# A change to a kernel

A Trainium2 kernel in raw Bass. Each change is traced through the code before it is run; then its result is given, and at the end why.

## The inputs

From the reference program:

~~~python
kernel_name = 'mk_seq_preln_d2_jaxref_r8_991cf0'
~~~

The reference program's inputs, by name, type and shape:

~~~text
L0_attn_x: float32 [1, 2048, 128]
L0_attn_in_proj_w: float32 [128, 512]
L0_attn_conv_w: float32 [256, 1, 4]
L0_attn_conv_b: float32 [256]
L0_attn_x_proj_w: float32 [256, 33]
L0_attn_dt_w: float32 [1, 256]
L0_attn_dt_b: float32 [256]
L0_attn_A_log: float32 [256, 16]
L0_attn_D_param: float32 [256]
L0_attn_out_proj_w: float32 [256, 128]
L0_ffn_shared_w1: float32 [512, 128]
L0_ffn_shared_w2: float32 [128, 512]
L0_ffn_experts_w1: float32 [8, 512, 128]
L0_ffn_experts_w2: float32 [8, 128, 512]
L0_ffn_gate_w: float32 [8, 128]
L1_attn_Wq_w: float32 [128, 128]
L1_attn_Wq_b: float32 [128]
L1_attn_Wk_w: float32 [128, 128]
L1_attn_Wk_b: float32 [128]
L1_attn_Wv_w: float32 [128, 128]
L1_attn_Wv_b: float32 [128]
L1_attn_convq_w: float32 [128, 128, 3]
L1_attn_convq_b: float32 [128]
L1_attn_convk_w: float32 [128, 128, 3]
L1_attn_convk_b: float32 [128]
L1_attn_qproj_w: float32 [128, 256]
L1_attn_qproj_b: float32 [128]
L1_attn_kproj_w: float32 [128, 256]
L1_attn_kproj_b: float32 [128]
L1_attn_tau1_w: float32 [256, 1, 3]
L1_attn_tau1_b: float32 [256]
L1_attn_tau2_w: float32 [16, 256, 1]
L1_attn_tau2_b: float32 [16]
L1_attn_del1_w: float32 [256, 1, 3]
L1_attn_del1_b: float32 [256]
L1_attn_del2_w: float32 [16, 256, 1]
L1_attn_del2_b: float32 [16]
L1_attn_out_w: float32 [128, 128]
L1_attn_out_b: float32 [128]
L1_ffn_W1: float32 [8, 128, 512]
L1_ffn_b1: float32 [8, 512]
L1_ffn_W2: float32 [8, 512, 128]
L1_ffn_b2: float32 [8, 128]
~~~

## The kernel

This version passes the check below. Parts that the changes do not touch are left out, as marked.

~~~python
from contextlib import ExitStack
import concourse.bass as bass
import numpy as np
from concourse import mybir
ALU = mybir.AluOpType
ACT = mybir.ActivationFunctionType
AX = mybir.AxisListType
F32 = mybir.dt.float32
BF16 = mybir.dt.bfloat16
T = 2048
NB = T // 128
NH = 16
NG = 16
C = 512
# ... lines 15 to 24 left out
    def wait_ge(self, sem, value):
        if value > self.past.get(sem.name, 0):
            self.past[sem.name] = value
            self.e.wait_ge(sem, value)
# ... lines 29 to 300 left out
def build(nc, A, out):
    with ExitStack() as ctx:
        S = Signals(nc, ctx)
        def sb(name, shape, dt=F32, stack=ctx):
            return stack.enter_context(nc.sbuf_tensor(name, shape, dt))
        PS = ctx.enter_context(nc.psum_tensor("PS", [128, 8, 512], F32))
        def bank(i):
            return PS[:, i, :]
        x_tok = sb("x_tok", [128, NB, 128])
# ... lines 310 to 312 left out
        cst = sb("cst", [128, 6])
# ... lines 314 to 329 left out
        D = sb("D", [128, 15360])
# ... lines 331 to 342 left out
        with ExitStack() as ph:
            def sa(name, shape, dt=F32):
                return sb(name, shape, dt, ph)
            w_in = D2[:, 6144:6656]
            w_cv = D2[:, 6656:7680].rearrange("p (j n) -> p j n", j=4)
# ... lines 348 to 351 left out
            w_db = sa("w_db", [128, 2])
# ... lines 353 to 356 left out
            Am = sa("Am", [128, 32])
# ... lines 358 to 369 left out
            U = [sa("U0", [128, 2, C])] + [pairs(D2[:, 1024 * i:1024 * i + 1024]) for i in range(2)]
            ZS = [sa("ZS0", [128, 2, C])] + [pairs(D2[:, 2048 + 1024 * i:3072 + 1024 * i]) for i in range(2)]
            DL = [pairs(D[:, 1024 * i:1024 * i + 1024]) for i in range(2)]
            DU = [pairs(D[:, 2048 + 1024 * i:3072 + 1024 * i]) for i in range(2)]
# ... lines 374 to 382 left out
            GO = [sa(f"GO{i}", [128, C])[:, :] for i in range(2)]
            FO = sa("FO", [128, C])
            SQ = [sa(f"SQ{i}", [128, C])[:, :] for i in range(2)]
            pp2, yy2, vv2 = (pp_, GO[0]), (yy, GO[1]), (vv[:, :], FO[:, :])
# ... lines 387 to 414 left out
            T1 = aa[:, 6656:11300].rearrange("p (e c) -> p e c", e=9)
            T2 = D2[:, 1920:7680].rearrange("p (e c) -> p e c", e=9)
            own0 = sa("own0", [128, 2184])
            own = [own0[:, :]] + [D[:, 2184 * i:2184 * i + 2184] for i in range(2)]
            HB3 = [D[:, 4368 + 512 * x:4880 + 512 * x] for x in range(5)]
            Ys = [D[:, 9728 + 128 * b:9856 + 128 * b] for b in range(BLOCKS)]
            YA = D[:, 8192:9728].rearrange("p (b d) -> p b d", b=SORTED_TOKENS)
            b2raw = D2[:, 0:1152].rearrange("p (e d) -> p e d", e=9)
            xnA = D2[:, 0:1536].rearrange("p (b d) -> p b d", b=SORTED_TOKENS)
            staged = [D2[:, 512 * i:512 * i + 512].rearrange("p (b d) -> p b d", b=4) for i in range(2)]
            def columns(b):
                return XN[:, 128 * b:128 * b + 128] if b < 12 else D2[:, 128 * b - 512:128 * b - 384]
            xs = nc.dram_tensor("xs", [128 * BLOCKS, 128], F32, kind="Internal").ap()
            ys = nc.dram_tensor("ys", [128 * BLOCKS, 128], F32, kind="Internal").ap()
            OH = sa("OH", [128, SORTED_TOKENS + 1, 8], BF16)[:, :, :]
            below = sa("below", [128, 128], BF16)[:, :]
            ones = sa("all1", [128, 128], BF16)[:, :]
            one8 = sa("one8", [128, 8])[:, :]
            bks = sa("bks", [128, BLOCKS])[:, :]
            RK = sa("RK", [128, SORTED_TOKENS + 1, 8])[:, :, :]
            nb = sa("nb", [128, 4, 8])
            RO = sa("RO", [128, SORTED_TOKENS, 8])[:, :, :]
            cb = sa("cb", [128, BLOCKS, 7])[:, :, :]
            place = sa("place", [128, SORTED_TOKENS])[:, :]
            placeI = sa("placeI", [128, SORTED_TOKENS], mybir.dt.uint32)[:, :]
            chosen = sa("chosen", [128, BLOCKS])[:, :]
            chosenI = sa("chosenI", [128, BLOCKS], mybir.dt.int32)[:, :]
            gh = nc.dram_tensor("gh", [8, 512], F32, kind="Internal").ap()
            HG = aa[:, 0:4096].rearrange("p (x t) -> p x t", x=8)
            HO = [aa[:, 4096 + 512 * x:4608 + 512 * x] for x in range(2)]
            HA = aa[:, 5120:5632]
            ov = out.rearrange("o (b p) d -> p (o b) d", p=128)
        def flat(v):
            return v.rearrange("p g c -> p (g c)")
# ... lines 449 to 455 stand in the diff
        def q_rows(qc):
            return 16 * 12 * (1 + qc // 2)
        def max_banks(m):
            return PS[:, 3 + 2 * (m % 2):5 + 2 * (m % 2), :]
        def freed(m):
            return S(f"m_free{m % 2}"), m // 2 + 1
        K_BANK = (7, 2, 2, 2)
        SUM_BANK = (6, 6, 6, 3)
        def down_bank(tc, x):
            return bank(6 if tc < 3 else 0 if x % 2 else 3)
        SORT_TABLES = 58 + BLOCKS
        def normed(c):
            return max(5 + c, 6)
        def tensor_program(e):
            w = Waits(e)
            def transposes(bk, xn, done):
                for b in range(4):
                    t = e.transpose(bank(bk)[:, b * 128:(b + 1) * 128], xn[:, b, :], ident[:, :])
                t.then_inc(done, 1)
            def start():
                w.wait_ge(S("const"), 2)
                w.wait_ge(S("p_xn"), 4)
                transposes(7, xn1, S("p_tp"))
                for g in range(2):
                    w.wait_ge(S("taps"), 1)
                    w.wait_ge(S("p_ln"), 1)
                    for back in range(4):
                        t = e.matmul(bank(7 - g)[:, back:C], w_cv[:, 3 - back, 128 * g:128 * g + 128],
                                     XN[:, 0:C - back], start=(back == 0), stop=(back == 3))
                    t.then_inc(S("p_mm_x"), 1)
                for g in range(2):
                    e.matmul(bank(5 - g), w_in[:, 256 + 128 * g:384 + 128 * g], XN[:, 0:C], start=True,
                             stop=True).then_inc(S("p_mm_z"), 1)
                for g in range(2):
                    w.wait_ge(S("p_u"), g + 1)
                    t = e.matmul(bank(3)[0:33, :], w_xp[:, g, :], U[0][:, g, :], start=(g == 0), stop=(g == 1))
                t.then_inc(S("p_mm_row"), 1)
                for g in range(2):
                    w.wait_ge(S("p_row"), 1)
                    e.matmul(bank(7 - g), w_dt[32:33, 128 * g:128 * g + 128], row[32:33, :], start=True,
                             stop=True).then_inc(S("p_mm_dt"), 1)
            def prolog(tc):
                ts = slice(512 * tc, 512 * tc + 512)
                Ux = U[tc % 3]
                yield from idle(4)
                w.wait_ge(S("p_xn"), 4 * tc + 4)
                w.wait_ge(S("p_dl"), 2 * tc)
                transposes(7, xn1, S("p_tp"))
                yield
                for g in range(2):
                    gs = slice(128 * g, 128 * g + 128)
                    w.wait_ge(S("p_ln"), tc + 1)
                    w.wait_ge(S("p_u"), 2 * tc + g)
                    for back in range(4):
                        t = e.matmul(bank(7), w_cv[:, 3 - back, gs], XN[:, 512 * tc - back:512 * tc - back + C],
# ... lines 511 to 513 left out
                for g in range(2):
                    if g:
                        w.wait_ge(S("p_z"), 2 * tc + 1)
                    else:
                        w.wait_ge(S("p_u"), 2 * tc + 2)
                    e.matmul(bank(7), w_in[:, 256 + 128 * g:384 + 128 * g], XN[:, ts], start=True, stop=True).then_inc(
# ... lines 520 to 522 left out
                for g in range(2):
                    w.wait_ge(S("p_u"), 2 * tc + g + 1)
# ... lines 525 to 528 left out
                for g in range(2):
# ... lines 530 to 532 left out
                    e.matmul(bank(7), w_dt[32:33, 128 * g:128 * g + 128], row[32:33, :], start=True,
                             stop=True).then_inc(S("p_mm_dt"), 1)
                    yield
                yield from idle(29)
            def sums(k):
                tc, n = divmod(k, 16)
                for g in range(2):
# ... lines 540 to 544 left out
                    if n == 1:
                        w.wait_ge(S("p_u"), 2 * tc + 2)
                        w.wait_ge(S("tables"), 10)
                        e.matmul(bank(g), skip[:, g, :], U[tc % 3][:, g, :], start=False, stop=False)
            def epilog(tc):
                Ux = U[tc % 3]
# ... lines 551 to 562 left out
                w.wait_ge(S("d_ffn"), W_FFN)
# ... lines 564 to 627 left out
            def later(tc):
# ... lines 629 to 631 left out
                w.wait_ge(S("p_dl"), 8)
# ... lines 633 to 636 left out
            def combine():
                for i, (cn, pn, wn) in enumerate((("convq", "qproj", "Wq"), ("convk", "kproj", "Wk"))):
                    w.wait_ge(S("p_dl"), 8)
                    w.wait_ge(S("c_bias"), 4 * i)
                    w.wait_ge(S("d_att"), W_ATT)
# ... lines 642 to 658 left out
            def made(c):
                w.wait_ge(S("p_ln"), normed(c))
                w.wait_ge(S("d_att"), W_ATT)
# ... lines 662 to 732 left out
            def early(u):
                b, pair, c = early_unit(u)
                landed(*range(c + 1))
                w.wait_ge(S("p_dl"), 8)
# ... lines 737 to 845 left out
            def ranks(m):
# ... lines 847 to 850 left out
                for b in range(SORTED_TOKENS):
                    n = SORTED_TOKENS - b
                    t = e.matmul(to[:, 8 * b + 8:].rearrange("p (b x) -> p b x", b=n), ones,
                                 OH[:, b:b + 1, :].to_broadcast([128, n, 8]), start=False, stop=(n == 1))
# ... lines 855 to 888 left out
                to = take_exp(s)
                w.wait_ge(S("d_exp"), W_EXPERTS)
                w.wait_ge(*freed(slot["flip"]))
                e.matmul(to, T1[:, x, 128 * j:128 * j + 128], XN[:, 1536:2048], start=True, stop=True).then_inc(
                    S("e_full"), 1)
                slot["hid", UNITS + i] = s + 1
            def down(d):
                x, j = divmod(d, 4)
                w.wait_ge(S("e_free"), slot["hid", UNITS + d])
                if x >= 2:
                    w.wait_ge(S("x_gated"), x - 1)
                else:
                    w.wait_ge(S("x_out"), BLOCKS)
                e.matmul(bank(4 + 2 * (x % 2)), T2[:, x, 128 * j:128 * j + 128], HB3[(UNITS + d) % 5], start=(j == 0),
                         stop=(j == 3)).then_inc(S("x_full"), 1)
            def fold(q, m):
                to = take_max(m)
                w.wait_ge(S("x_sum"), 7)
                for b in range(4):
                    t = e.transpose(to[:, 0, 128 * b:128 * b + 128], HA[:, 128 * b:128 * b + 128], ident[:, :])
                t.then_inc(S("m_full"), 1)
            attention_order(ATT_IDLE | dict(maxima=maxima, finish=finish, score=score, pv=pv, turn=turn,
                                            heads=heads, project=project, flip=flip, gates=gates, ranks=ranks,
                                            column=column, sorted_up=sorted_up, sorted_down=sorted_down, up=up,
                                            down=down, fold=fold))
        def scalar_program(e):
            w = Waits(e)
            def scaled(i, tc, xn, st, pre):
                w.wait_ge(S(pre + "_shift"), i + 1)
                w.wait_ge(S(pre + "_tp"), i)
                for b in range(4):
                    e.activation(xn[:, b, :], x_tok[:, 4 * tc + b, :], ACT.Identity, bias=shift[:, st + b:st + b + 1],
                                 scale=rstd[:, st + b:st + b + 1]).then_inc(S(pre + "_xn"), 1)
            def start():
# ... lines 923 to 928 stand in the diff
                    e.activation(U[0][:, g, :], bank(7 - g), ACT.Silu, bias=w_cb[:, g:g + 1]).then_inc(S("p_u"), 1)
                for g in range(2):
                    w.wait_ge(S("p_mm_z"), g + 1)
                    e.activation(ZS[0][:, g, :], bank(5 - g), ACT.Silu).then_inc(S("p_z"), 1)
                w.wait_ge(S("p_mm_row"), 1)
                e.activation(row[0:33, :], bank(3)[0:33, :], ACT.Copy).then_inc(S("p_row"), 1)
                e.activation(Am[:, :], w_al[:, :, :].rearrange("p g n -> p (g n)"), ACT.Exp).then_inc(S("Am"), 1)
                w.wait_ge(S("Am"), 1)
                e.mul(Am[:, :], Am[:, :], -1.0).then_inc(S("Am"), 1)
                for g in range(2):
                    w.wait_ge(S("p_mm_dt"), g + 1)
# ... lines 940 to 946 stand in the diff
                        w.wait_ge(S("const"), 8)
                        w.wait_ge(S("s_exp"), g + 1)
                        w.wait_ge(S("s_vv"), g + 1)
                        w.wait_ge(S("s_sq"), n - 2)
                        e.activation(SQ[g], yy2[g], ACT.Square, bias=cst[:, 2 * r:2 * r + 1]).then_inc(S("s_sq"), 1)
                        w.wait_ge(S("s_sq"), n + 1)
                        if r:
                            w.wait_ge(S("s_pp"), 2 * r + g - 1)
                        e.activation(bank(7 - g), SQ[g], ACT.Square, bias=cst[:, 2 * r + 1:2 * r + 2]).then_inc(
                            S("s_sq"), 1)
            def prolog(tc):
                Ux, Zx = U[tc % 3], ZS[tc % 3]
                yield from idle(3)
                scaled(tc, tc, xn1, 4 * (tc % 2), "p")
                yield
                w.wait_ge(S("p_tp"), tc + 1)
                e.activation(XN[:, 512 * tc:512 * tc + 512], bank(7), ACT.Copy).then_inc(S("p_ln"), 1)
                yield
                for g in range(2):
                    w.wait_ge(S("p_mm_x"), 2 * tc + g + 1)
                    w.wait_ge(S("mm_out"), tc - 2)
                    e.activation(Ux[:, g, :], bank(7), ACT.Silu, bias=w_cb[:, g:g + 1]).then_inc(S("p_u"), 1)
                    yield
                for g in range(2):
                    w.wait_ge(S("p_mm_z"), 2 * tc + g + 1)
                    w.wait_ge(S("y"), 2 * (tc - 2))
                    e.activation(Zx[:, g, :], bank(7), ACT.Silu).then_inc(S("p_z"), 1)
                    yield
                yield
                w.wait_ge(S("p_mm_row"), tc + 1)
                w.wait_ge(S("p_mm_dt"), 2 * tc)
                w.wait_ge(S("d_bc"), 16 * tc)
                e.activation(row[0:33, :], bank(7)[0:33, :], ACT.Copy).then_inc(S("p_row"), 1)
                yield
                yield
                for g in range(2):
                    n, i = 2 * tc + g, 2 * tc + g - 2
                    w.wait_ge(S("p_mm_dt"), n + 1)
                    w.wait_ge(S("p_dl"), 2 * tc)
                    e.activation(vp[g], bank(7), ACT.Relu, bias=w_db[:, g:g + 1]).then_inc(S("p_vv"), 1)
                    e.activation(ey[g], bank(7), ACT.Abs, bias=w_db[:, g:g + 1]).then_inc(S("p_spa"), 1)
# ... lines 988 to 990 left out
                for g in range(2):
# ... lines 992 to 994 left out
                    w.wait_ge(S("p_dl"), 2 * tc + g)
                    for r in range(3):
                        n = 6 * i + 2 * r
                        w.wait_ge(S("p_sq"), n)
                        e.activation(SQ[r % 2], ey[g], ACT.Square, bias=cst[:, 2 * r:2 * r + 1]).then_inc(S("p_sq"), 1)
                        w.wait_ge(S("p_sq"), n + 1)
                        e.activation(SQ[r % 2] if r else bank(7), SQ[r % 2], ACT.Square,
                                     bias=cst[:, 2 * r + 1:2 * r + 2]).then_inc(S("p_sq"), 1)
                        yield from idle(2)
                    yield from idle(3)
            def rows(k):
                tc, n = divmod(k, 16)
                for g in range(2):
                    c = 16 * g + n
                    w.wait_ge(S("Am"), 2)
                    w.wait_ge(S("p_dl"), 2 * tc + g + 1)
                    w.wait_ge(S("sX"), 2 * (k - 2))
                    e.activation(ab[k % 3][:, g, :], DL[tc % 2][:, g, :], ACT.Exp, scale=Am[:, c:c + 1]).then_inc(
# ... lines 1013 to 1030 left out
            def ffn(tc):
                for n in range(36):
# ... lines 1033 to 1035 left out
                    e.activation(HB1[i % 6], bank(4 + i % 2), ACT.Silu).then_inc(S("hid"), 1)
# ... lines 1037 to 1060 left out
            def conv(c, i, to, to_last, done):
                a, b = RANGE[c]
                n = min(b - a, C)
                if c == 0:
                    e.activation(C3[i][:, 0:1], bank(to)[:, 0:1], ACT.Identity, bias=ends[:, 2 * i:2 * i + 1])
                elif c == 3:
                    e.activation(C3[i][:, C:C + 1], bank(to_last)[:, 0:1], ACT.Identity,
                                 bias=ends[:, 2 * i + 1:2 * i + 2])
                o = 0 if c else 1
                e.activation(C3[i][:, o:n], bank(to)[:, o:n], ACT.Identity, bias=cols[:, 4 + i:5 + i]).then_inc(
                    S(done), 1)
            def gate(c, out_, M, bias, to, to_last, done):
                a, b = RANGE[c]
                n = min(b - a, C)
                if c == 3:
                    e.activation(out_[:, C:C + 1], bank(to_last)[0:M, 0:1], ACT.Sigmoid, bias=bias)
                e.activation(out_[:, 0:n], bank(to)[0:M, 0:n], ACT.Sigmoid, bias=bias).then_inc(S(done), 1)
# ... lines 1078 to 1134 left out
                    e.activation(Pt[K % 3][:, c:c + 512], bank((s + hh) % 3), ACT.Exp).then_inc(S("e_free"), 1)
            def heads(q, m):
                w.wait_ge(S("m_full"), m + 1)
                e.activation(att, max_banks(m)[:, 0, :], ACT.Copy).then_inc(freed(m)[0], 1)
            def flip(q, m):
                w.wait_ge(S("m_full"), m + 1)
                e.activation(XN[:, 512 * q:512 * q + 512], max_banks(m)[:, 0, :], ACT.Copy).then_inc(freed(m)[0], 1)
            def gates(q, m):
                w.wait_ge(S("m_full"), m + 1)
                e.activation(gT[:, :], max_banks(m)[0:8, 0, :], ACT.Copy, scale=0.5).then_inc(freed(m)[0], 1)
            def ranks(m):
                w.wait_ge(S("m_full"), m + 1)
                e.activation(RK.rearrange("p b x -> p (b x)"), max_banks(m)[:, 0, 0:8 * SORTED_TOKENS + 8],
                             ACT.Copy).then_inc(freed(m)[0], 1)
            def sorted_up(u, s):
                b, x = divmod(u, 2)
                w.wait_ge(S("e_full"), s + 1)
                if u >= 5:
                    w.wait_ge(S("x_full"), u - 4)
                for j in range(4):
                    c = 516 * x + 512 + j
                    t = e.activation(HB3[u % 5][:, 128 * j:128 * j + 128], bank(s % 3)[:, 128 * j:128 * j + 128],
                                     ACT.Relu, bias=own[b % 3][:, c:c + 1])
                t.then_inc(S("e_free"), 1)
            def up(i, s):
                x, j = divmod(i, 4)
                w.wait_ge(S("e_full"), s + 1)
                w.wait_ge(S("x_full"), UNITS + i - 4)
                e.activation(HB3[(UNITS + i) % 5], bank(s % 3), ACT.Relu, bias=T1[:, x, 512 + j:513 + j]).then_inc(
                    S("e_free"), 1)
            slot = {}
            attention_order(ATT_IDLE | dict(finish=finish, score=score, evac=evac, turn=turn, heads=heads, flip=flip,
                                            gates=gates, ranks=ranks, sorted_up=sorted_up, up=up))
        def vector_program(e):
# ... lines 1169 to 1179 stand in the diff
                yield
                w.wait_ge(S(pre + "_st"), 8 * i + 4)
                for b in range(4):
# ... lines 1183 to 1190 stand in the diff
                            w.wait_ge(S("s_pp"), 2 * r + g - 1)
                        w.wait_ge(S("s_sq"), 4 * r + 2 * g + 2)
                        e.scalar_tensor_tensor(out=pp2[g], in0=bank(7 - g), scalar=more, in1=pp2[g] if r else yy2[g],
                                               op0=ALU.add, op1=ALU.mult).then_inc(S("s_pp"), 1)
                for g in range(2):
                    w.wait_ge(S("s_pp"), 5 + g)
# ... lines 1197 to 1204 stand in the diff
                    i = 2 * tc + g - 2
                    if g:
                        yield from idle(2)
                    for r, (_, _, more) in enumerate(QUARTICS):
                        yield
                        if r:
                            w.wait_ge(S("p_pp"), 3 * i + r)
                        else:
                            w.wait_ge(S("p_dl"), i + 2)
                        w.wait_ge(S("p_sq"), 6 * i + 2 * r + 2)
                        e.scalar_tensor_tensor(out=bank(7), in0=SQ[r % 2] if r else bank(7), scalar=more,
                                               in1=bank(7) if r else ey[g], op0=ALU.add, op1=ALU.mult).then_inc(S("p_pp"), 1)
                        yield
                    w.wait_ge(S("p_pp"), 3 * i + 3)
                    w.wait_ge(S("p_vv"), i + 1)
                    w.wait_ge(S("a"), 32 * (tc - 1))
                    e.scalar_tensor_tensor(out=Dx[:, g, :], in0=bank(7), scalar=LEAD, in1=vp[g], op0=ALU.mult,
                                           op1=ALU.add).then_inc(S("p_dl"), 1)
                    yield
            def scanP(k, g):
                w.wait_ge(S("clamp"), k + 1)
                w.wait_ge(S("starts"), 1)
                w.wait_ge(S("sX"), 2 * k + g)
                e.tensor_tensor_scan(out=bank(3), data0=bank(2), data1=ab[k % 3][:, g, :], initial=0.0, op0=ALU.max,
                                     op1=ALU.mult).then_inc(S("sP"), 1)
            def mulW(k, g):
                w.wait_ge(S("sP"), 2 * k + g + 1)
                w.wait_ge(S("wB"), k + 1)
                e.scalar_tensor_tensor(out=bank(3), in0=bank(3), scalar=1.0, in1=wb[k % 4][:, g, :], op0=ALU.min,
                                       op1=ALU.mult).then_inc(S("mW"), 1)
            def scanX(k, g):
                tc, n = divmod(k, 16)
                w.wait_ge(S("mW"), 2 * k + g + 1)
                w.wait_ge(S("hl"), max(k - 15, min(k - 1, 48)))
                w.wait_ge(S("xC"), k - 1)
                e.tensor_tensor_scan(out=pb[k % 2][:, g, :], data0=ab[k % 3][:, g, :], data1=bank(3),
                                     initial=hl[:, 16 * g + n:16 * g + n + 1] if tc else 0.0, op0=ALU.mult,
                                     op1=ALU.add).then_inc(S("sX"), 1)
            def collect(tc):
                Ux, Zx = U[tc % 3], ZS[tc % 3]
                for g in range(2):
                    w.wait_ge(S("mm_sum"), 2 * (16 * tc + 15) + g + 1)
                    w.wait_ge(S("p_du"), 2 * tc + g + 1)
                    w.wait_ge(S("p_z"), 2 * tc + 2)
                    e.scalar_tensor_tensor(out=Ux[:, g, :], in0=bank(g), scalar=1.0, in1=Zx[:, g, :], op0=ALU.mult,
                                           op1=ALU.mult).then_inc(S("y"), 1)
            def epilog(tc):
                yield from idle(4)
                xs = x_tok[:, 4 * tc:4 * tc + 4, :].rearrange("p b d -> p (b d)")
# ... lines 1254 to 1259 left out
            def gates(tc):
# ... lines 1261 to 1263 left out
                def bc(v):
                    return v.unsqueeze(2).to_broadcast([128, 4, 8])
                def first_max(n, mv_, onehot):
# ... lines 1267 to 1271 left out
                    e.tensor_tensor(tmp, tmp, rank[:, :, :], ALU.mult).then_inc(S("gt"), 1)
# ... lines 1273 to 1280 left out
                e.scalar_tensor_tensor(out=lg, in0=oh[:, :, :], scalar=-3.0e38, in1=lg, op0=ALU.mult,
# ... lines 1282 to 1293 left out
                e.tensor_tensor(mx[:, 2, :], mx[:, 2, :], mx[:, 3, :], ALU.mult).then_inc(S("gt"), 1)
                e.tensor_tensor(oh[:, :, :], oh[:, :, :], bc(mx[:, 3, :]), ALU.mult).then_inc(S("gt"), 1)
                w.wait_ge(S("gt"), n + 15)
                e.tensor_tensor(second, second, bc(mx[:, 2, :]), ALU.mult).then_inc(S("gt"), 1)
# ... lines 1298 to 1301 left out
            def gate_expert(tc, x):
# ... lines 1303 to 1306 left out
                e.scalar_tensor_tensor(out=GO[x % 2], in0=down_bank(tc, x), scalar=1.0, in1=GB[n % 3], op0=ALU.mult,
                                       op1=ALU.mult).then_inc(S("gated"), 1)
            def ffn(tc):
# ... lines 1310 to 1321 left out
                xs = x_tok[:, 4 * tc:4 * tc + 4, :].rearrange("p b d -> p (b d)")
# ... lines 1323 to 1325 left out
            def later(tc):
                w.wait_ge(S("x_ffn"), tc + 1)
                w.wait_ge(S("p_dl"), 8)
                yield from norm(4 + tc, tc, 4 * (tc % 2), "p")
            def combine():
                for i, (cn, pn) in enumerate((("convq", "qproj"), ("convk", "kproj"))):
                    bias = cols[:, 4 + i:5 + i]
# ... lines 1333 to 1337 left out
                    e.tensor_tensor(bias, bias, bank(7)[:, 400:401], ALU.add).then_inc(S("c_bias"), 1)
                    w.wait_ge(S("c_bias"), 4 * i + 1)
                    e.tensor_tensor(bias, bias, bank(7)[:, 401:402], ALU.add).then_inc(S("c_bias"), 1)
                    w.wait_ge(S("c_bias"), 4 * i + 2)
                    for x in range(2):
                        e.tensor_tensor(ends[:, 2 * i + x:2 * i + x + 1], bias, bank(7)[:, 402 + x:403 + x],
# ... lines 1344 to 1356 left out
            def taps(c, g):
# ... lines 1358 to 1361 left out
                w.wait_ge(S("d_att"), W_ATT)
                w.wait_ge(S("edge"), 2)
                e.tensor_scalar(t, xnT[:, a:b], t1w[:, 1, g, 0:1], t1w[:, 1, g, 3:4], ALU.mult, ALU.add).then_inc(
                    S("t1"), 1)
                for j in (1, 2):
                    w.wait_ge(S("t1"), base + j)
                    e.scalar_tensor_tensor(out=t, in0=xnT[:, a + j:b + j], scalar=t1w[:, 1, g, j:j + 1], in1=t,
                                           op0=ALU.mult, op1=ALU.add).then_inc(S("t1"), 1)
            def kside(c):
                a, b = RANGE[c]
                w.wait_ge(S("mm_gate_d"), c)
                taps(c, 0)
                yield
                taps(c, 1)
# ... lines 1376 to 1381 left out
            def qside(c):
# ... lines 1383 to 1394 left out
                e.scalar_tensor_tensor(out=C3[0][:, 0:n], in0=C3[0][:, 0:n], scalar=float(8.0 ** -0.5),
                                       in1=tauC[:, 0:n], op0=ALU.mult, op1=ALU.mult).then_inc(S("q_tau"), 1)
# ... lines 1397 to 1451 left out
            def turn(G, m):
# ... lines 1453 to 1461 left out
                e.tensor_tensor(at[:, :, 32 * hg:32 * hg + 32].rearrange("p b (h r) -> p b h r", h=4), v7[:, :, :, 0:8],
                                rv.to_broadcast([128, 4, 4, 8]), ALU.mult).then_inc(freed(m)[0], 1)
            def project(q, m):
                xs = x_tok[:, 4 * q:4 * q + 4, :]
# ... lines 1466 to 1471 left out
            def choose(q):
# ... lines 1473 to 1478 left out
                def count(dst, src, x0, x1, n):
                    x = x1 - x0
                    w.wait_ge(S("h_cnt"), n)
                    e.tensor_tensor(ck[:, :, 0:x], src.unsqueeze(2).to_broadcast([128, 4, x]), kk[:, :, x0:x1],
# ... lines 1483 to 1488 left out
                e.scalar_tensor_tensor(out=tr, in0=b_, scalar=-8.0, in1=a_, op0=ALU.mult, op1=ALU.add).then_inc(
                    S("h_cnt"), 1)
                w.wait_ge(S("h_cnt"), n + 6)
                if q < 3:
                    e.tensor_tensor(OH[:, 4 * q:4 * q + 4, :], eA[:, 0, :, :], tr.unsqueeze(2).to_broadcast([128, 4, 8]),
                                    ALU.is_equal).then_inc(S("h_gate"), 1)
                    return
                e.tensor_tensor(G2[:, :, :, :], eA[:, :, :, :],
                                tr.unsqueeze(1).unsqueeze(3).to_broadcast([128, 2, 4, 8]), ALU.is_equal).then_inc(
# ... lines 1498 to 1502 left out
            def sorting():
# ... lines 1504 to 1507 left out
                e.tensor_scalar(n1_, RK[:, SORTED_TOKENS, :], 1.0 / 128, 0.498, ALU.mult, ALU.add).then_inc(done, 1)
# ... lines 1509 to 1516 left out
                e.tensor_tensor_scan(out=incl, data0=one8, data1=n1_, initial=0.0, op0=ALU.mult, op1=ALU.add).then_inc(
# ... lines 1518 to 1523 left out
                e.scalar_tensor_tensor(out=RO, in0=base.unsqueeze(1).to_broadcast([128, SORTED_TOKENS, 8]), scalar=128.0,
                                       in1=RK[:, 0:SORTED_TOKENS, :], op0=ALU.mult, op1=ALU.add).then_inc(done, 1)
                yield
                w.wait_ge(done, 6)
                e.tensor_tensor(RO, RO, OH[:, 0:SORTED_TOKENS, :], ALU.mult).then_inc(done, 1)
# ... lines 1529 to 1532 left out
                e.tensor_tensor(cb, bks.unsqueeze(2).to_broadcast([128, BLOCKS, 7]),
                                incl[:, 0:7].unsqueeze(1).to_broadcast([128, BLOCKS, 7]), ALU.is_ge).then_inc(done, 1)
# ... lines 1535 to 1564 left out
            def sorted_down(u):
# ... lines 1566 to 1570 left out
                e.scalar_tensor_tensor(out=Ys[b], in0=bank(4 + 2 * (b % 2))[:, 0:128], scalar=0.5,
                                       in1=own[b % 3][:, 1544:1672], op0=ALU.mult, op1=ALU.add).then_inc(S("x_out"), 1)
            def added(q):
                xs_ = x_tok[:, 4 * q:4 * q + 4, :]
                w.wait_ge(S("d_ya"), 16 * SORTED_TOKENS)
                e.tensor_tensor(xs_, xs_, YA[:, 4 * q:4 * q + 4, :], ALU.add).then_inc(S("added"), 1)
            def down(d):
# ... lines 1578 to 1584 left out
                e.scalar_tensor_tensor(out=HO[x % 2] if x else HA, in0=bank(4 + 2 * (x % 2)),
                                       scalar=h_b2[:, x:x + 1], in1=HG[:, x, :], op0=ALU.add,
                                       op1=ALU.mult).then_inc(S("x_gated"), 1)
# ... lines 1588 to 1591 left out
            def fold(q, m):
                xs_ = x_tok[:, 4 * q:4 * q + 4, :].rearrange("p b d -> p (b d)")
                w.wait_ge(S("m_full"), m + 1)
                e.tensor_tensor(xs_, xs_, max_banks(m)[:, 0, :], ALU.add).then_inc(freed(m)[0], 1)
            attention_order(ATT_IDLE | dict(maxima=maxima, finish=finish, turn=turn, project=project, choose=choose,
                                            ranks=ranks, places=lambda: pull(places), column=column, pick=pick,
                                            score=score, sorted_down=sorted_down, added=added, down=down, fold=fold))
        def gpsimd_program(e):
            w = Waits(e)
            e.memset(ident[:, :], 0.0).then_inc(S("const"), 1)
            w.wait_ge(S("const"), 1)
            e.affine_select(out=ident[:, :], in_=ident[:, :], compare_op=ALU.not_equal, fill=1.0, base=0,
                            pattern=[[-1, 128]], channel_multiplier=1).then_inc(S("const"), 1)
            for i, shifts in enumerate(QUARTICS):
                for j in range(2):
                    e.memset(cst[:, 2 * i + j:2 * i + j + 1], shifts[j]).then_inc(S("const"), 1)
            e.memset(mhalf[:, :], -0.5).then_inc(S("const"), 1)
            e.memset(starts[:, :], 0.0).then_inc(S("const"), 1)
            w.wait_ge(S("const"), 10)
            e.memset(starts[:, 0:C:32], E20).then_inc(S("const"), 1)
            def power(i, st, pre, each=3):
                n = each * i
                w.wait_ge(S(pre + "_st"), 8 * i + 8)
                e.tensor_scalar(rstd[:, st:st + 4], mv[:, st:st + 4, 1], 1e-5, None, ALU.add).then_inc(
                    S(pre + "_pw"), 1)
                if each == 3:
                    e.tensor_scalar(shift[:, st:st + 4], mv[:, st:st + 4, 0], -1.0, None, ALU.mult).then_inc(
                        S(pre + "_pw"), 1)
                w.wait_ge(S(pre + "_pw"), n + each - 1)
                e.tensor_tensor(rstd[:, st:st + 4], rstd[:, st:st + 4], mhalf[:, 0:4], ALU.pow).then_inc(
                    S(pre + "_pw"), 1)
                if each == 3:
                    w.wait_ge(S(pre + "_pw"), n + 3)
                    e.tensor_tensor(shift[:, st:st + 4], shift[:, st:st + 4], rstd[:, st:st + 4], ALU.mult).then_inc(
                        S(pre + "_shift"), 1)
            def start():
                power(0, 0, "p")
                for x in range(8):
                    e.memset(rank[:, :, x], 8.0 - x).then_inc(S("tables"), 1)
# ... lines 1631 to 1640 stand in the diff
                yield from idle(13)
                for g in range(2):
                    yield from idle(8)
                    w.wait_ge(S("p_dl"), 2 * tc + g + 1)
                    w.wait_ge(S("p_u"), 2 * tc + g + 1)
                    w.wait_ge(S("wB"), 16 * (tc - 1))
                    e.tensor_tensor(DU[tc % 2][:, g, :], DL[tc % 2][:, g, :], U[tc % 3][:, g, :], ALU.mult).then_inc(
                        S("p_du"), 1)
                    yield
            def mulB(k):
                tc = k // 16
                w.wait_ge(S(f"d_B{k % 3}"), 16 * (k // 3 + 1))
                w.wait_ge(S("mm_sum"), 2 * (k - 3))
                w.wait_ge(S("p_du"), 2 * tc + 2)
                e.tensor_tensor(wb[k % 4], DU[tc % 2][:, :, :], Bb[k % 3].unsqueeze(1).to_broadcast([128, 2, C]),
                                ALU.mult).then_inc(S("wB"), 1)
            def mulC(k):
                tc, n = divmod(k, 16)
                w.wait_ge(S("sX"), 2 * k + 2)
                w.wait_ge(S(f"d_C{k % 3}"), 16 * (k // 3 + 1))
                e.tensor_tensor(wb[k % 4], pb[k % 2], Cb[k % 3].unsqueeze(1).to_broadcast([128, 2, C]),
                                ALU.mult).then_inc(S("xC"), 1)
                if tc < 3:
                    e.tensor_copy(hl[:, :].rearrange("p (g n) -> p g n", g=2)[:, :, n:n + 1],
                                  pb[k % 2][:, :, C - 1:C]).then_inc(S("hl"), 1)
            def clamp(k):
                a = flat(ab[k % 3])
                w.wait_ge(S("a"), 2 * k + 2)
                e.tensor_scalar(a, a, 1.0, 1e-8, ALU.min, ALU.max).then_inc(S("clamp"), 1)
            def epilog(tc):
                yield from idle(6)
                power(tc, 8 + 4 * (tc % 2), "e")
                yield from idle(4 + ready(tc))
            def ffn(tc):
                def add(x):
# ... lines 1676 to 1717 left out
            def tside(c):
                a, b = RANGE[c]
                n = b - a
                def taps(g):
# ... lines 1722 to 1724 left out
                    w.wait_ge(S("d_att"), W_ATT)
# ... lines 1726 to 1728 left out
                    e.tensor_scalar(t, xnT[:, a:b], t1w[:, 0, g, 0:1], t1w[:, 0, g, 3:4], ALU.mult, ALU.add).then_inc(
                        S("t2"), 1)
                    for j in (1, 2):
                        w.wait_ge(S("t2"), base + 2 * j - 1)
                        e.tensor_scalar(m, xnT[:, a + j:b + j], t1w[:, 0, g, j:j + 1], None, ALU.mult).then_inc(S("t2"), 1)
                        w.wait_ge(S("t2"), base + 2 * j)
                        e.tensor_tensor(t, t, m, ALU.add).then_inc(S("t2"), 1)
                taps(0)
                yield
                taps(1)
# ... lines 1739 to 1766 left out
            def turn(G, m):
                if G:
                    return
                for q in range(4):
                    xs = x_tok[:, 4 * q:4 * q + 4, :]
                    e.tensor_tensor(xs, xs, bb[:, 1:2, :].to_broadcast([128, 4, 128]), ALU.add).then_inc(S("x_bias"), 1)
# ... lines 1773 to 1787 left out
            def weights(x):
# ... lines 1789 to 1793 left out
                e.tensor_scalar(T2[:, 0:8, 512:640], T2[:, 0:8, 512:640], 0.5, None, ALU.mult).then_inc(S("b2s"), 1)
            def project(q, m):
                power(q, 4 * q, "h", 2)
                w.wait_ge(S("h_pw"), 2 * q + 2)
                w.wait_ge(S("h_st"), 8 * q + 8)
                if q < 3:
                    w.wait_ge(S("b2s"), 1)
                    xn = xnA[:, 4 * q:4 * q + 4, :]
                else:
                    w.wait_ge(S("d_exp"), W_EXPERTS)
                    xn = xn4[:, :, :]
                for b in range(4):
                    e.tensor_scalar(xn[:, b, :], x_tok[:, 4 * q + b, :], mv[:, 4 * q + b, 0:1],
                                    rstd[:, 4 * q + b:4 * q + b + 1], ALU.subtract, ALU.mult).then_inc(S("h_xn"), 1)
            def scatter(b):
                w.wait_ge(S("place"), PLACED)
                w.wait_ge(S("d_exp"), W_EXPERTS)
                w.wait_ge(S("h_xn"), 12)
                e.indirect_dma_start(xs, bass.IndirectOffsetOnAxis(placeI[:, b:b + 1], 0), xnA[:, b, :], None).then_inc(
                    S("d_xs"), 16)
            def score(G, kb, n, s):
                slot["last score"] = s + 2
            def pick(b):
                w.wait_ge(S("place"), CHOSEN)
                w.wait_ge(S("d_exp"), W_EXPERTS)
                w.wait_ge(S("b2s"), 2)
                if b in (1, 2):
                    w.wait_ge(S("e_full"), slot["last score"])
                elif b:
                    w.wait_ge(S("x_out"), b - 2)
                x = e.value_load(chosenI[0:1, b:b + 1], min_val=0, max_val=7)
                e.tensor_copy(own[b % 3][:, 1032:2184], D2[:, bass.ds(x * 640 + 1920, 1152)]).then_inc(S("own2"), 1)
            def gather(b):
                w.wait_ge(S("d_ys"), 16 * BLOCKS)
                w.wait_ge(S("e_full"), slot["last score"])
                e.indirect_dma_start(YA[:, b, :], None, ys, bass.IndirectOffsetOnAxis(placeI[:, b:b + 1], 0)).then_inc(
                    S("d_ya"), 16)
            slot = {}
            attention_order(ATT_IDLE | dict(finish=finish, turn=turn, project=project, weights=weights, scatter=scatter,
# ... lines 1833 to 1841 stand in the diff
            e.dma_start(w_dt[32:33, :], A["L0_attn_dt_w"]).then_inc(S("d_scan"), 16)
# ... lines 1843 to 1848 stand in the diff
            e.dma_start(f_g[:, :], A["L0_ffn_gate_w"]).then_inc(S("d_ffn"), 16)
            e.dma_start(f_w1[:, 0, :], A["L0_ffn_shared_w1"]).then_inc(S("d_ffn"), 16)
            e.dma_start(f_w1[:, 1:9, :], A["L0_ffn_experts_w1"].rearrange("e d h -> d e h")).then_inc(S("d_ffn"), 16)
            e.dma_start(f_w2[:, 0, :, :], A["L0_ffn_shared_w2"].rearrange("(k p) d -> p k d", p=128)).then_inc(
                S("d_ffn"), 16)
            for x in range(8):
                e.dma_start(f_w2[:, 1 + x, :, :], A["L0_ffn_experts_w2"][x].rearrange("(k p) d -> p k d",
                                                                                     p=128)).then_inc(S("d_ffn"), 16)
            for nm_ in ("Wq", "Wk", "Wv", "out"):
                e.dma_start(W[nm_][:, :], A[f"L1_attn_{nm_}_w"]).then_inc(S("d_att"), 16)
            for nm_ in ("convq", "convk"):
                e.dma_start(W[nm_][:, :, :], A[f"L1_attn_{nm_}_w"]).then_inc(S("d_att"), 16)
            for nm_ in ("qproj", "kproj"):
                e.dma_start(W[nm_][:, :, :], A[f"L1_attn_{nm_}_w"].rearrange("(g p) n -> p g n", p=128)).then_inc(
                    S("d_att"), 16)
            e.dma_start(cols[:, :], A["cols"]).then_inc(S("d_att"), 16)
            e.dma_start(t1w[:, :, :, :], A["t1w"]).then_inc(S("d_att"), 16)
            e.dma_start(t2w[:, :, :], A["L1_attn_tau2_w"].rearrange("(p g) n -> p g n", g=2)).then_inc(S("d_att"), 16)
            e.dma_start(d2w[:, :, :], A["L1_attn_del2_w"].rearrange("(p g) n -> p g n", g=2)).then_inc(S("d_att"), 16)
            e.dma_start(bb[:, 0, :], A["L1_attn_Wv_b"].partition_broadcast(128)).then_inc(S("d_att"), 16)
            e.dma_start(bb[:, 1, :], A["L1_attn_out_b"].partition_broadcast(128)).then_inc(S("d_att"), 16)
            def start():
                w.wait_ge(S("p_row"), 1)
                e.dma_start(bc[0], row[0:32, :]).then_inc(S("d_bc"), 16)
            def prolog(tc):
                yield from idle(10)
                w.wait_ge(S("p_row"), tc + 1)
                e.dma_start(bc[tc], row[0:32, :]).then_inc(S("d_bc"), 16)
                yield from idle(25)
            def rows(k):
                tc, n = divmod(k, 16)
                w.wait_ge(S("d_bc"), 16 * (tc + 1))
                w.wait_ge(S("wB"), k - 2)
                e.dma_start(Bb[k % 3], bc[tc, n, :].partition_broadcast(128)).then_inc(S(f"d_B{k % 3}"), 16)
                w.wait_ge(S("xC"), k - 2)
                e.dma_start(Cb[k % 3], bc[tc, 16 + n, :].partition_broadcast(128)).then_inc(S(f"d_C{k % 3}"), 16)
# ... lines 1885 to 1889 left out
            def ffn(tc):
                def gate_row(x):
# ... lines 1892 to 1897 left out
                    e.dma_start(GB[n % 3], gd[tc, x - 1, :].partition_broadcast(128)).then_inc(S(f"d_G{n % 3}"), 16)
# ... lines 1899 to 1955 left out
            e.dma_start(b2raw[:, 0:8, :], A["b2_rows"].partition_broadcast(128)).then_inc(S("d_exp"), 16)
            e.dma_start(b2raw[:, 8, :], A["b2_rows"][0].partition_broadcast(128)).then_inc(S("d_exp"), 16)
            e.dma_start(h_b2[:, :], A["L1_ffn_b2"]).then_inc(S("d_exp"), 16)
# ... lines 1959 to 1970 left out
            def weights(x):
                e.dma_start(T1[:, x, 0:512], A["L1_ffn_W1"][x % 8]).then_inc(S("d_exp"), 16)
                e.dma_start(T1[:, x, 512:516], A["L1_ffn_b1"][:, x % 8, :]).then_inc(S("d_exp"), 16)
                e.dma_start(T2[:, x, 0:512].rearrange("p (k d) -> p k d", k=4),
                            A["L1_ffn_W2"][x % 8].rearrange("(k p) d -> p k d", p=128)).then_inc(S("d_exp"), 16)
# ... lines 1976 to 1988 left out
            def gates(q, m):
# ... lines 1990 to 1993 left out
                e.dma_start(HG, gh.partition_broadcast(128)).then_inc(S("d_H"), 16)
# ... lines 1995 to 1999 left out
            def added(q):
                w.wait_ge(S("added"), q + 1)
                e.dma_start(ov[:, 4 * q:4 * q + 4, :], x_tok[:, 4 * q:4 * q + 4, :]).then_inc(S("d_out"), 16)
            def fold(q, m):
                w.wait_ge(*freed(m))
                e.dma_start(ov[:, 4 * q:4 * q + 4, :], x_tok[:, 4 * q:4 * q + 4, :]).then_inc(S("d_out"), 16)
# ... lines 2006 to 2024 left out
def kernel(**inputs):
# ... lines 2026 to 2031 left out
    lay["conv_taps"] = lay.pop("L0_attn_conv_w")[:, 0, :].T
# ... lines 2033 to 2067 left out
~~~

## The check

Each version is built for the chip and then run in the instruction-level simulator with its race detector on. The run must end, and the outputs must be finite and agree with the reference within bounds. A version can fail by a data race, a semaphore race, a deadlock, NaN or inf, wrong values, a read of memory that it has not written, or a refusal by the build. The simulator fills memory that was never written with NaN and refuses most reads of bytes that still belong to an earlier tile. The race detector takes semaphore waits and drains, with what follows from them, as order. Queue order serves between TensorE's matmuls and transposes, except in the row-tile case below; on another engine it does not order a compute instruction's write after an earlier compute instruction's read, whatever the distance. It also counts as data races, when nothing orders them, two engines on one PSUM bank and 32-partition quadrant, reads included; two matmuls from different row tiles of one tiling mode into one bank and quadrant; and two Pool instructions in which different Q7 cores both read or both write the same 16 partitions, the cores being counted from each operand's start partition. A wait on an engine's compute instruction covers its earlier compute instructions. Most reads of SBUF or PSUM bytes last written under another tensor's name are refused, padding included.

## Change 1, to the kernel above

~~~diff
--- before.py
+++ after.py
@@ -449,7 +449,7 @@
         def meet(e, w):
             e.drain().then_inc(S("end"), 1)
             w.wait_ge(S("end"), 5)
-        X_IN, W_SCAN, W_FFN, W_ATT = 16, 16 * 9, 16 * 12, 16 * 14
+        X_IN, W_TAPS, W_SCAN, W_FFN, W_ATT = 16, 16 * 2, 16 * 7, 16 * 12, 16 * 14
         KEY_ROWS = 16 * 18
         W_EXPERTS = 16 * 35
         PLACED, CHOSEN = 10, 12
@@ -923,6 +923,8 @@
                 scaled(0, 0, xn1, 0, "p")
                 w.wait_ge(S("p_tp"), 1)
                 e.activation(XN[:, 0:C], bank(7), ACT.Copy).then_inc(S("p_ln"), 1)
+                w.wait_ge(S("const"), 8)
+                e.activation(Am[:, 0:1], cst[:, 0:1], ACT.Silu)
                 w.wait_ge(S("d_scan"), W_SCAN)
                 for g in range(2):
                     w.wait_ge(S("p_mm_x"), g + 1)
@@ -940,7 +942,6 @@
                     e.activation(yy2[g], bank(7 - g), ACT.Abs, bias=w_db[:, g:g + 1]).then_inc(S("s_abs"), 1)
                     w.wait_ge(S("s_abs"), g + 1)
                     e.activation(yy2[g], yy2[g], ACT.Exp, scale=-1.0).then_inc(S("s_exp"), 1)
-                    e.activation(vv2[g], bank(7 - g), ACT.Relu, bias=w_db[:, g:g + 1]).then_inc(S("s_vv"), 1)
                 for r in range(3):
                     for g in range(2):
                         n = 4 * r + 2 * g
@@ -1169,11 +1170,6 @@
             w = Waits(e)
             e.memset(xnT[:, 0:1], 0.0).then_inc(S("edge"), 1)
             e.memset(xnT[:, T + 1:T + 2], 0.0).then_inc(S("edge"), 1)
-            w.wait_ge(S("d_scan"), W_SCAN)
-            e.tensor_tensor(w_cv[:, :, :], w_cv[:, :, :], w_in[:, 0:256].unsqueeze(1).to_broadcast([128, 4, 256]),
-                            ALU.mult).then_inc(S("taps"), 1)
-            w.wait_ge(S("const"), 11)
-            e.tensor_copy(bank(2), starts[:, :]).then_inc(S("starts"), 1)
             def norm(i, tc, st, pre, pause=2):
                 for b in range(4):
                     e.bn_stats(st6[:, st + b, :], x_tok[:, 4 * tc + b, :]).then_inc(S(pre + "_st"), 1)
@@ -1183,8 +1179,17 @@
                     e.bn_aggr(mv[:, st + b, :], st6[:, st + b, :]).then_inc(S(pre + "_st"), 1)
                 yield from idle(pause + 2)
             def start():
-                w.wait_ge(S("d_x"), X_IN)
+                w.wait_ge(S("d_x0"), X_IN)
                 drain(norm(0, 0, 0, "p"))
+                w.wait_ge(S("d_taps"), W_TAPS)
+                e.tensor_tensor(w_cv[:, :, :], w_cv[:, :, :], w_in[:, 0:256].unsqueeze(1).to_broadcast([128, 4, 256]),
+                                ALU.mult).then_inc(S("taps"), 1)
+                w.wait_ge(S("const"), 11)
+                e.tensor_copy(bank(2), starts[:, :]).then_inc(S("starts"), 1)
+                w.wait_ge(S("d_scan"), W_SCAN)
+                for g in range(2):
+                    w.wait_ge(S("s_abs"), g + 1)
+                    e.tensor_scalar(vv2[g], bank(7 - g), w_db[:, g:g + 1], 0.0, ALU.add, ALU.max).then_inc(S("s_vv"), 1)
                 for r, (_, _, more) in enumerate(QUARTICS):
                     for g in range(2):
                         if r:
@@ -1197,8 +1202,13 @@
                     w.wait_ge(S("s_vv"), g + 1)
                     e.scalar_tensor_tensor(out=DL[0][:, g, :], in0=pp2[g], scalar=LEAD, in1=vv2[g], op0=ALU.mult,
                                            op1=ALU.add).then_inc(S("p_dl"), 1)
+                for g in range(2):
+                    w.wait_ge(S("p_dl"), g + 1)
+                    w.wait_ge(S("p_u"), g + 1)
+                    e.tensor_tensor(DU[0][:, g, :], DL[0][:, g, :], U[0][:, g, :], ALU.mult).then_inc(S("p_du"), 1)
             def prolog(tc):
                 Dx = DL[tc % 2]
+                w.wait_ge(S("d_x"), X_IN)
                 yield from norm(tc, tc, 4 * (tc % 2), "p")
                 yield from idle(11)
                 for g in range(2):
@@ -1631,10 +1641,6 @@
                 w.wait_ge(S("d_scan"), W_SCAN)
                 for g in range(2):
                     e.tensor_scalar(skip[:, g, :], ident[:, :], w_D[:, g:g + 1], None, ALU.mult).then_inc(S("tables"), 1)
-                for g in range(2):
-                    w.wait_ge(S("p_dl"), g + 1)
-                    w.wait_ge(S("p_u"), g + 1)
-                    e.tensor_tensor(DU[0][:, g, :], DL[0][:, g, :], U[0][:, g, :], ALU.mult).then_inc(S("p_du"), 1)
             def prolog(tc):
                 yield
                 power(tc, 4 * (tc % 2), "p")
@@ -1833,9 +1839,10 @@
                                             score=score, pick=pick, gather=gather))
         def sync_program(e):
             w = Waits(e)
-            e.dma_start(x_tok[:, :, :], A["L0_attn_x"].rearrange("o (b p) d -> p (o b) d", p=128)).then_inc(S("d_x"), 16)
-            e.dma_start(w_in[:, :], A["L0_attn_in_proj_w"]).then_inc(S("d_scan"), 16)
-            e.dma_start(w_cv[:, :, :], A["conv_taps"].partition_broadcast(128)).then_inc(S("d_scan"), 16)
+            tokens = A["L0_attn_x"].rearrange("o (b p) d -> p (o b) d", p=128)
+            e.dma_start(x_tok[:, 0:4, :], tokens[:, 0:4, :]).then_inc(S("d_x0"), 16)
+            e.dma_start(w_in[:, :], A["L0_attn_in_proj_w"]).then_inc(S("d_taps"), 16)
+            e.dma_start(w_cv[:, :, :], A["conv_taps"].partition_broadcast(128)).then_inc(S("d_taps"), 16)
             e.dma_start(w_cb[:, :], A["L0_attn_conv_b"]).then_inc(S("d_scan"), 16)
             e.dma_start(w_xp[:, :, :], A["L0_attn_x_proj_w"].rearrange("(g p) n -> p g n", p=128)).then_inc(
                 S("d_scan"), 16)
@@ -1843,6 +1850,7 @@
             e.dma_start(w_db[:, :], A["L0_attn_dt_b"]).then_inc(S("d_scan"), 16)
             e.dma_start(w_al[:, :, :], A["L0_attn_A_log"].rearrange("(g p) n -> p g n", p=128)).then_inc(
                 S("d_scan"), 16)
+            e.dma_start(x_tok[:, 4:16, :], tokens[:, 4:16, :]).then_inc(S("d_x"), 16)
             e.dma_start(w_D[:, :], A["L0_attn_D_param"]).then_inc(S("d_scan"), 16)
             e.dma_start(w_out[:, :, :], A["L0_attn_out_proj_w"].rearrange("(g p) n -> p g n", p=128)).then_inc(
                 S("d_scan"), 16)
~~~

### Trace

1. The hunks, in order.
- Constants: `W_TAPS` = 32 is new, and `W_SCAN` falls from 144 to 112.
- Scalar `start`: a dummy Silu from `cst[:, 0:1]` to `Am[:, 0:1]`, behind `const` 8.
- Scalar: the Relu into `vv2[g]` with its `s_vv` increment is removed.
- Vector head: the taps multiply and the copy of `starts` to bank 2 are removed.
- Vector `start`: waits on `d_x0`; taps and `starts` come back after the norm; a `d_scan` wait and a `tensor_scalar` into `vv2[g]` from bank 7-g are added.
- Vector: `DU[0]` multiplies with `p_du` are added, and `prolog` gains a `d_x` wait.
- Pool `start`: the `DU[0]` multiplies and their waits on `p_dl` and `p_u` are removed.
- Sync: the x load splits into blocks 0:4 (`d_x0`) and 4:16 (`d_x`); `w_in` and `w_cv` move to `d_taps`.

2. Semaphore totals. On `d_scan` there remain `w_cb`, `w_xp`, `w_dt`, `w_db`, `w_al`, `w_D` and `w_out`: seven DMAs, 112, which equals `W_SCAN`. On `d_taps` there are two, 32. `d_x0` and `d_x` have one each, 16. Each visible wait is for the full total. The Trainium skill's DMA page warns that an intermediate count does not tell which bytes landed; no visible wait uses one. The tuple has five names and five values. Closed.

3. Do all readers of `w_in` and `w_cv` still follow their load? The vector multiply follows `w.wait_ge(S("d_taps"), W_TAPS)`. The tensor engine's first reader is behind `w.wait_ge(S("taps"), 1)`, and the later `w_in[:, 256 + ...]` reads come after that wait on the same queue. `w_cb` is read by the scalar engine after its `d_scan` wait. `w_xp` is read after `p_u`, which the scalar engine raises after that wait. `w_dt` is read after `p_row`, later still. `w_al` and scalar's `w_db` reads follow too. Closed by `taps` and `d_scan`.

4. Do readers of `x_tok[:, 4:16, :]` follow the second load? For tc = 1 the vector prolog runs `w.wait_ge(S("d_x"), X_IN)` before `norm`. Scalar's `scaled(1, ...)` waits for `p_shift` 2, which Pool raises after `p_st` 16, which vector raises after the `d_x` wait. So the scalar read is ordered transitively; tc = 2 and 3 go the same way. For tc = 0, `norm(0, 0, 0, "p")` and `scaled(0, ...)` touch blocks 0:4 only, behind `d_x0`. The epilog slice for tc = 0, `x_tok[:, 4 * tc:4 * tc + 4, :]`, is disjoint from the running DMA. Closed.

5. The dummy Silu. `const` counts ident 1 and 2, then six `cst` memsets 3 to 8, so at 8 `cst[:, 0:1]` is written. Its output `Am[:, 0:1]` is rewritten by the Exp without a wait naming the dummy. Is that write after write ordered? Between them scalar waits `p_mm_row` 1. That matmul comes after tensor's wait on `p_u` 2, which scalar raised after the dummy, and a wait on an engine's compute instruction covers its earlier compute instructions. Ordered. All of `Am` is overwritten by the Exp, so the dummy value does not survive. The later `const` 8 wait being skipped by `past` is harmless, since the same engine already made it.

6. `vv2` on vector. Trip g = 0: scalar does Abs from bank 7 and raises `s_abs` 1; vector waits `s_abs` 1 and reads bank 7. Meanwhile scalar runs Exp on `yy2[0]`, in SBUF, then Abs from bank 6. Banks 7 and 6 differ. Trip g = 1: vector reads bank 6 after `s_abs` 2. Scalar's first PSUM write, `e.activation(bank(7 - g), SQ[g], ...)` for r = 0, is behind `w.wait_ge(S("s_vv"), g + 1)`, so vector's read of that bank has ended. While scalar writes bank 7, vector may read bank 6: separate banks. The tensor write of bank 7-g is before `s_abs` through `p_mm_dt`. Does tensor reuse bank 7 too early? Its prolog(1) waits `p_dl` 2, which vector raises after these reads. No conflict.

7. Operands of that instruction: one PSUM input, a `[128, 1]` fp32 pointer scalar `w_db[:, g:g + 1]`, an immediate 0.0, add then max, output in SBUF. The skill's VectorE page describes scalars as an immediate or a `[P, 1]` operand, and its PSUM page allows one PSUM tensor input. The value is max(x + b, 0), equal to the Relu with bias. `w_db` has landed by vector's own `d_scan` wait. The reads of `vv2[g]` wait `s_vv` g+1, a self wait that survives, since the wait was not made earlier on vector.

8. Can `s_vv` and `s_abs` deadlock? Scalar reaches the Abs without needing `s_vv`. Vector reaches its `s_abs` wait after `d_x0`, norm, `d_taps`, `const` 11 and `d_scan`, none of which depends on scalar. Tensor needs `taps`, which vector raises after the norm and before any wait on scalar. Pool raises all eleven `const` before `power`. No cycle. `s_vv` now has vector as its only visible incrementer.

9. `starts` to bank 2: written after `const` 11; `scanP` waits `starts` 1. The start matmuls use banks 7 to 3, not 2. Closed.

10. `DU[0]` on vector. Inputs: `DL[0]` behind `p_dl` g+1 and `U[0]` behind `p_u` g+1. `p_du` now has two incrementers: vector for 1 and 2, Pool from 3. Could a wait for `p_du` 2 be met by Pool's increments? Pool's prolog(1) multiply waits `p_dl` 3, which vector raises after both `DU[0]` instructions; the covering rule makes vector's two increments earlier. For tc = 2 and 3 only Pool increments. No semaphore race.

11. Write after read on the new reader. `DL[0]` is rewritten by vector in prolog(2), and queue order does not order that after vector's own read. Vector waits `p_sq` there; scalar issued those squares after `w.wait_ge(S("p_dl"), 2 * tc)` = 4, raised by vector after the `DU[0]` reads. Ordered round the loop. `U[0]` is rewritten in `collect(0)` behind `p_du` g+1, a self wait on the read itself. `DU[0]` is rewritten by Pool in prolog(2) after `p_dl` 5, which covers vector's write, and after `wB` 16, which covers Pool's own reads.

12. Waits lost from Pool with the removed block: `p_dl` 2 and `p_u` 2. `mulB(0)` waits `p_du` 2, raised by vector after it observed both, so Pool keeps that order. `power(1)` writes `rstd` and `shift` 4:8, not the 0:4 that scalar read. Pool's `tables` increments still total ten. Closed.

13. The aliases behind `vv`, `vp` and `wb` and the body of `Signals` stand in omitted lines. Vector's uses of `vv2` end before `p_dl` 2, as the old reads did, so later writers ordered by `p_dl` stay ordered.

14. Weighing. No fault was met. The riskiest new access is vector's read of banks 7 and 6 beside scalar's Square writes there; it closes at `w.wait_ge(S("s_vv"), g + 1)` on scalar and `w.wait_ge(S("s_abs"), g + 1)` on vector. The next is the two-engine `p_du`, closed by Pool's `p_dl` 3 wait. The forecast is that the version passes.

Verdict before the run: it passes the check (chance of passing: 86 in 100).

### Result

The version passed the check. It also gave the right result on a Trainium2 chip.

## Why change 1 passed

A near version failed with a data race:

~~~text
PsumBankConflict: PSUM bank conflict (core 0): Activation READ(PS) and the earlier DVE READ(PS) both use PSUM bank 7, partitions 0-31, and nothing orders them: the earlier instruction is DVE instruction #13 and engine Activation is only synchronized with DVE instructions through #11.
[cut]
~~~

From that version to this one:

~~~diff
--- before.py
+++ after.py
@@ -1189,5 +1189,5 @@
                 w.wait_ge(S("d_scan"), W_SCAN)
                 for g in range(2):
-                    w.wait_ge(S("p_mm_dt"), g + 1)
+                    w.wait_ge(S("s_abs"), g + 1)
                     e.tensor_scalar(vv2[g], bank(7 - g), w_db[:, g:g + 1], 0.0, ALU.add, ALU.max).then_inc(S("s_vv"), 1)
                 for r, (_, _, more) in enumerate(QUARTICS):
~~~

The riskiest place is bank 7-g just after `p_mm_dt`: scalar's Abs reads it, and the Relu that followed on scalar is now vector's `tensor_scalar`. Two engines on one bank and 32-partition quadrant conflict even when both only read. The check states that rule, and the Trainium skill's PSUM page says the chip raises an error for such reads.

The line that holds is `w.wait_ge(S("s_abs"), g + 1)`: vector starts on bank 7-g only after the Abs has finished. Then `w.wait_ge(S("s_vv"), g + 1)` keeps scalar's first Square write to that bank behind vector's read.

The near version waited on `p_mm_dt`, which orders vector after the matmul only, leaving scalar's Abs and vector's read of bank 7 free to overlap. Its message names two reads, Activation and DVE #13, bank 7, with Activation synchronized only through #11. Counting vector's printed instructions from 1 (two memsets, four `bn_stats`, four `bn_aggr`, taps, copy), #13 is likely the first `tensor_scalar` and #11 the taps multiply, which reaches scalar through the tensor engine. The Abs as the other party is likely too. Before the change both reads were on scalar, so no second engine was involved. The passing version also gave the right result on a chip; the near version on a chip: not run.

The trace in hindsight. Step 6 decided it: "raises `s_abs` 1; vector waits `s_abs` 1 and reads bank 7" orders the two reads that the near version left loose.

Step 14 is false in one attribution: for "scalar's Square writes there" it credits `s_abs` as well. The Squares are held by `s_vv` alone; `s_abs` holds off the Abs read, the pair of the near version's message.

The recount agrees elsewhere: 7 × 16 = 112, 2 × 16 = 32, eleven `const`, `p_du` 1 and 2 on vector and from 3 on Pool.

Step 6's "in SBUF" for `yy2[0]` and step 13's aliases rest on left-out lines; for the check, the pass settles them.

To carry over. When a PSUM read moves to another engine, check that it waits for the other engine's own read of that bank and quadrant, not just for the matmul that filled it.
